# Moving the wait for the ring-priming DMAs from input loading to the expert loop, and splitting the normalised residual add between the scalar and vector engines

A Trainium2 kernel in raw Bass, reviewed for correctness before it was run.

## The reference

~~~python
import numpy as np
import jax
import jax.numpy as jnp
def _softmax(x, axis=-1):
    return jax.nn.softmax(x, axis=axis)
def _gelu(x):
    return jax.nn.gelu(x, approximate=True)
def _silu(x):
    return jax.nn.silu(x)
def _sigmoid(x):
    return jax.nn.sigmoid(x)
def _layernorm(x, axis=-1, eps=1e-05):
    m = jnp.mean(x, axis=axis, keepdims=True)
    v = jnp.var(x, axis=axis, keepdims=True)
    return (x - m) / jnp.sqrt(v + eps)
def _scatter_add(tgt, idx, src, axis=0):
    return tgt.at[idx].add(src)
def _segment_sum(src, seg, n):
    return jax.ops.segment_sum(src, seg, n)
kernel_name = 'mk_macaron_d2_jaxref_r8_182807'
def setup_inputs(seed: int=0):
    np.random.seed(seed)
    _w = jnp.asarray
    def _L0_attn_setup():
        import jax, jax.numpy as jnp
        from jax import lax
        import numpy as np
        B, S, D = (4, 256, 128)
        D_INNER, D_STATE, D_CONV = (256, 16, 4)
        def silu(v):
            return v * jax.nn.sigmoid(v)
        key = jax.random.key(seed)
        ks = jax.random.split(key, 7)
        return {'x': jax.random.normal(ks[0], (B, S, D), jnp.float32), 'w_in': jax.random.normal(ks[1], (D, 2 * D_INNER), jnp.float32) * 0.02, 'conv_w': jax.random.normal(ks[2], (D_INNER, 1, D_CONV), jnp.float32) * 0.1, 'conv_b': jax.random.normal(ks[3], (D_INNER,), jnp.float32) * 0.01, 'w_B': jax.random.normal(ks[4], (D_INNER, D_STATE), jnp.float32) * 0.02, 'w_C': jax.random.normal(ks[5], (D_STATE, D_INNER), jnp.float32) * 0.02, 'w_out': jax.random.normal(ks[6], (D_INNER, D), jnp.float32) * 0.02}
    _L0_attn_in = _L0_attn_setup()
    def _L0_ffn_setup():
        import jax, jax.numpy as jnp
        import numpy as np
        B, S, D, E, H, DO = (4, 256, 128, 8, 512, 128)
        TOP_K = 2
        LN_EPS = 1e-05
        key = jax.random.key(seed)
        ks = jax.random.split(key, 9)
        s = 0.02
        return {'x': jax.random.normal(ks[0], (B, S, D), dtype=jnp.float32), 'W1': jax.random.normal(ks[1], (E, D, H), dtype=jnp.float32) * s, 'b1': jnp.zeros((E, H), dtype=jnp.float32), 'W2': jax.random.normal(ks[2], (E, H, DO), dtype=jnp.float32) * s, 'b2': jnp.zeros((E, DO), dtype=jnp.float32), 'gate_W': jax.random.normal(ks[3], (D, E), dtype=jnp.float32) * s, 'shared_W': jax.random.normal(ks[4], (D, DO), dtype=jnp.float32) * s, 'shared_b': jnp.zeros((DO,), dtype=jnp.float32), 'gamma': jnp.ones((DO,), dtype=jnp.float32), 'beta': jnp.zeros((DO,), dtype=jnp.float32)}
    _L0_ffn_in = _L0_ffn_setup()
    def _L1_attn_setup():
        import jax, jax.numpy as jnp
        import numpy as np
        N_HEAD = 8
        HEAD = 64
        RATIO = 2
        DEG = 2
        N_EMBD = 128
        QKV = (RATIO + 2) * N_HEAD * HEAD
        def _rope(t):
            B, T, h, d = t.shape
            div = 2.0 * np.pi / float(T) ** (np.arange(0, d, 2, dtype=np.float32) / d)
            ang = jnp.arange(T, dtype=jnp.float32)[:, None] * jnp.asarray(div)[None, :]
            sin = jnp.repeat(jnp.sin(ang), 2, axis=-1)[None, :, None, :]
            cos = jnp.repeat(jnp.cos(ang), 2, axis=-1)[None, :, None, :]
            x1 = t[..., ::2]
            x2 = t[..., 1::2]
            rot = jnp.stack((-x2, x1), axis=-1).reshape(t.shape)
            return t * cos + rot * sin
        key = jax.random.key(seed)
        k1, k2, k3 = jax.random.split(key, 3)
        B, T = (1, 256)
        x = jax.random.normal(k1, (B, T, N_EMBD), dtype=jnp.float32)
        w_attn = jax.random.normal(k2, (N_EMBD, QKV + N_HEAD), dtype=jnp.float32) * N_EMBD ** (-0.5)
        w_proj = jax.random.normal(k3, (RATIO * N_HEAD * HEAD, N_EMBD), dtype=jnp.float32) * (RATIO * N_HEAD * HEAD) ** (-0.5)
        ln_w = jnp.ones((HEAD,), dtype=jnp.float32)
        return {'x': x, 'w_attn': w_attn, 'w_proj': w_proj, 'ln_w': ln_w}
    _L1_attn_in = _L1_attn_setup()
    def _L1_ffn_setup():
        import math
        import jax, jax.numpy as jnp
        import numpy as np
        NUM_EXPERTS = 8
        CAPACITY_FACTOR = 1.5
        key = jax.random.key(seed)
        ks = jax.random.split(key, 4)
        B, T, D, F, E = (4, 256, 128, 512, NUM_EXPERTS)
        scale = 0.02
        return {'x': jax.random.normal(ks[0], (B, T, D), dtype=jnp.float32), 'router_w': jax.random.normal(ks[1], (E, D), dtype=jnp.float32) * scale, 'w1': jax.random.normal(ks[2], (E, D, F), dtype=jnp.float32) * scale, 'b1': jnp.zeros((E, F), dtype=jnp.float32), 'w2': jax.random.normal(ks[3], (E, F, D), dtype=jnp.float32) * scale, 'b2': jnp.zeros((E, D), dtype=jnp.float32)}
    _L1_ffn_in = _L1_ffn_setup()
    _d = {'L0_attn_x': _L0_attn_in['x'], 'L0_attn_w_in': _L0_attn_in['w_in'], 'L0_attn_conv_w': _L0_attn_in['conv_w'], 'L0_attn_conv_b': _L0_attn_in['conv_b'], 'L0_attn_w_B': _L0_attn_in['w_B'], 'L0_attn_w_C': _L0_attn_in['w_C'], 'L0_attn_w_out': _L0_attn_in['w_out'], 'L0_ffn_W1': _L0_ffn_in['W1'], 'L0_ffn_b1': _L0_ffn_in['b1'], 'L0_ffn_W2': _L0_ffn_in['W2'], 'L0_ffn_b2': _L0_ffn_in['b2'], 'L0_ffn_gate_W': _L0_ffn_in['gate_W'], 'L0_ffn_shared_W': _L0_ffn_in['shared_W'], 'L0_ffn_shared_b': _L0_ffn_in['shared_b'], 'L0_ffn_gamma': _L0_ffn_in['gamma'], 'L0_ffn_beta': _L0_ffn_in['beta'], 'L1_attn_w_attn': _L1_attn_in['w_attn'], 'L1_attn_w_proj': _L1_attn_in['w_proj'], 'L1_attn_ln_w': _L1_attn_in['ln_w'], 'L1_ffn_router_w': _L1_ffn_in['router_w'], 'L1_ffn_w1': _L1_ffn_in['w1'], 'L1_ffn_b1': _L1_ffn_in['b1'], 'L1_ffn_w2': _L1_ffn_in['w2'], 'L1_ffn_b2': _L1_ffn_in['b2']}
    _x0 = _d['L0_attn_x']
    _d['L0_attn_x'] = jax.random.normal(jax.random.fold_in(jax.random.key(seed), 1), (8, 512, 128), dtype=_x0.dtype)
    del _x0
    return _d
def reference(L0_attn_x, L0_attn_w_in, L0_attn_conv_w, L0_attn_conv_b, L0_attn_w_B, L0_attn_w_C, L0_attn_w_out, L0_ffn_W1, L0_ffn_b1, L0_ffn_W2, L0_ffn_b2, L0_ffn_gate_W, L0_ffn_shared_W, L0_ffn_shared_b, L0_ffn_gamma, L0_ffn_beta, L1_attn_w_attn, L1_attn_w_proj, L1_attn_ln_w, L1_ffn_router_w, L1_ffn_w1, L1_ffn_b1, L1_ffn_w2, L1_ffn_b2):
    def _L0_attn_ref(x, w_in, conv_w, conv_b, w_B, w_C, w_out):
        import jax, jax.numpy as jnp
        from jax import lax
        import numpy as np
        B, S, D = (4, 256, 128)
        D_INNER, D_STATE, D_CONV = (256, 16, 4)
        def silu(v):
            return v * jax.nn.sigmoid(v)
        d_inner = conv_w.shape[0]
        d_conv = conv_w.shape[2]
        xz = x @ w_in
        xp, z = jnp.split(xz, 2, axis=-1)
        xc = lax.conv_general_dilated(xp.transpose(0, 2, 1), conv_w, window_strides=(1,), padding=[(d_conv - 1, 0)], dimension_numbers=('NCH', 'OIH', 'NCH'), feature_group_count=d_inner)
        xc = (xc + conv_b[None, :, None]).transpose(0, 2, 1)
        xc = silu(xc)
        h0 = jnp.zeros((xc.shape[0], w_B.shape[1]), xc.dtype)
        def step(h, xt):
            h = h * 0.9 + 0.1 * (xt @ w_B)
            return (h, h @ w_C)
        _, ys = lax.scan(step, h0, xc.transpose(1, 0, 2))
        y = ys.transpose(1, 0, 2) * silu(z)
        return y @ w_out
    def _L0_ffn_ref(x, W1, b1, W2, b2, gate_W, shared_W, shared_b, gamma, beta):
        import jax, jax.numpy as jnp
        import numpy as np
        B, S, D, E, H, DO = (4, 256, 128, 8, 512, 128)
        TOP_K = 2
        LN_EPS = 1e-05
        d = x.shape[-1]
        flat = x.reshape(-1, d)
        n_exp = gate_W.shape[-1]
        probs = jax.nn.softmax(flat @ gate_W, axis=-1)
        topk_w, topk_idx = jax.lax.top_k(probs, TOP_K)
        topk_w = topk_w / topk_w.sum(axis=-1, keepdims=True)
        combine = (jax.nn.one_hot(topk_idx, n_exp, dtype=flat.dtype) * topk_w[..., None]).sum(axis=1)
        out = 0.5 * jax.nn.gelu(flat @ shared_W + shared_b, approximate=False)
        for e in range(n_exp):
            h = jax.nn.gelu(flat @ W1[e] + b1[e], approximate=False)
            out = out + combine[:, e:e + 1] * (h @ W2[e] + b2[e])
        mean = out.mean(axis=-1, keepdims=True)
        var = ((out - mean) ** 2).mean(axis=-1, keepdims=True)
        out = (out - mean) * jax.lax.rsqrt(var + LN_EPS) * gamma + beta
        return out.reshape(*x.shape[:-1], out.shape[-1])
    def _L1_attn_ref(x, w_attn, w_proj, ln_w):
        import jax, jax.numpy as jnp
        import numpy as np
        N_HEAD = 8
        HEAD = 64
        RATIO = 2
        DEG = 2
        N_EMBD = 128
        QKV = (RATIO + 2) * N_HEAD * HEAD
        def _rope(t):
            B, T, h, d = t.shape
            div = 2.0 * np.pi / float(T) ** (np.arange(0, d, 2, dtype=np.float32) / d)
            ang = jnp.arange(T, dtype=jnp.float32)[:, None] * jnp.asarray(div)[None, :]
            sin = jnp.repeat(jnp.sin(ang), 2, axis=-1)[None, :, None, :]
            cos = jnp.repeat(jnp.cos(ang), 2, axis=-1)[None, :, None, :]
            x1 = t[..., ::2]
            x2 = t[..., 1::2]
            rot = jnp.stack((-x2, x1), axis=-1).reshape(t.shape)
            return t * cos + rot * sin
        B, T, C = x.shape
        h, d, r = (N_HEAD, HEAD, RATIO)
        hq = r * h
        qkvg = x @ w_attn
        q = qkvg[..., :hq * d].reshape(B, T, hq, d)
        k = qkvg[..., hq * d:(hq + h) * d].reshape(B, T, h, d)
        v = qkvg[..., (hq + h) * d:QKV].reshape(B, T, h, d)
        log_g = jax.nn.log_sigmoid(6.906768 + qkvg[..., QKV:])
        q = _rope(q)
        k = _rope(k)
        k = jnp.repeat(k, r, axis=2)
        v = jnp.repeat(v, r, axis=2)
        log_G = jnp.repeat(jnp.cumsum(log_g, axis=1), r, axis=2).transpose(0, 2, 1)
        scale = 1.0 / d ** 0.5
        s = jnp.einsum('bthd,bshd->bhts', q, k) * scale
        logits = DEG * jnp.log(jnp.abs(s) + 1e-30) + log_G[:, :, :, None] - log_G[:, :, None, :]
        mask = jnp.tril(jnp.ones((T, T), dtype=bool))
        logits = jnp.where(mask, logits, -jnp.inf)
        m = jax.lax.stop_gradient(jnp.max(logits, axis=-1, keepdims=True))
        a = jnp.exp(logits - m)
        if DEG % 2 == 1:
            a = a * jnp.sign(s)
        a = jnp.where(mask, a, 0.0)
        num = jnp.einsum('bhts,bshd->bthd', a, v)
        den = jnp.sum(a, axis=-1).transpose(0, 2, 1)
        y = num / (den[..., None] + 1e-06)
        mu = jnp.mean(y, axis=-1, keepdims=True)
        var = jnp.mean((y - mu) ** 2, axis=-1, keepdims=True)
        y = (y - mu) / jnp.sqrt(var + 1e-09) * ln_w
        return y.reshape(B, T, hq * d) @ w_proj
    def _L1_ffn_ref(x, router_w, w1, b1, w2, b2):
        import math
        import jax, jax.numpy as jnp
        import numpy as np
        NUM_EXPERTS = 8
        CAPACITY_FACTOR = 1.5
        B, T, D = x.shape
        E = router_w.shape[0]
        N = B * T
        C = max(math.ceil(CAPACITY_FACTOR * N / E), 1)
        x_flat = x.reshape(N, D)
        logits = x_flat @ router_w.T
        probs = jax.nn.softmax(logits, axis=-1)
        chosen_e = jnp.argmax(probs, axis=-1)
        chosen_p = jnp.max(probs, axis=-1)
        onehot = jax.nn.one_hot(chosen_e, E, dtype=jnp.float32)
        pos = jnp.take_along_axis(jnp.cumsum(onehot, axis=0), chosen_e[:, None], axis=1)[:, 0] - 1.0
        pos = pos.astype(jnp.int32)
        kept = pos < C
        pos_c = jnp.clip(pos, 0, C - 1)
        buf = jnp.zeros((E, C, D), dtype=x.dtype).at[chosen_e, pos_c].add(x_flat * kept[:, None].astype(x.dtype))
        h = jax.nn.gelu(jnp.einsum('ecd,edf->ecf', buf, w1) + b1[:, None, :], approximate=False)
        eo = jnp.einsum('ecf,efd->ecd', h, w2) + b2[:, None, :]
        y = eo[chosen_e, pos_c] * (chosen_p * kept.astype(x.dtype))[:, None]
        return y.reshape(B, T, D)
    x = L0_attn_x
    x = x + 0.5 * _L0_ffn_ref(_layernorm(x, axis=-1), L0_ffn_W1, L0_ffn_b1, L0_ffn_W2, L0_ffn_b2, L0_ffn_gate_W, L0_ffn_shared_W, L0_ffn_shared_b, L0_ffn_gamma, L0_ffn_beta)
    x = x + _L0_attn_ref(_layernorm(x, axis=-1), L0_attn_w_in, L0_attn_conv_w, L0_attn_conv_b, L0_attn_w_B, L0_attn_w_C, L0_attn_w_out)
    x = x + 0.5 * _L0_ffn_ref(_layernorm(x, axis=-1), L0_ffn_W1, L0_ffn_b1, L0_ffn_W2, L0_ffn_b2, L0_ffn_gate_W, L0_ffn_shared_W, L0_ffn_shared_b, L0_ffn_gamma, L0_ffn_beta)
    x = x + 0.5 * _L1_ffn_ref(_layernorm(x, axis=-1), L1_ffn_router_w, L1_ffn_w1, L1_ffn_b1, L1_ffn_w2, L1_ffn_b2)
    x = x + _L1_attn_ref(_layernorm(x, axis=-1), L1_attn_w_attn, L1_attn_w_proj, L1_attn_ln_w)
    x = x + 0.5 * _L1_ffn_ref(_layernorm(x, axis=-1), L1_ffn_router_w, L1_ffn_w1, L1_ffn_b1, L1_ffn_w2, L1_ffn_b2)
    return x
_drawn_inputs = setup_inputs
def setup_inputs(seed=0):
    import zlib
    import numpy as np
    out = dict(_drawn_inputs(seed))
    spreads = {'L0_ffn_b1': (0.0, 0.1),
     'L0_ffn_b2': (0.0, 0.1),
     'L0_ffn_shared_b': (0.0, 0.1),
     'L0_ffn_gamma': (1.0, 0.2),
     'L0_ffn_beta': (0.0, 0.1),
     'L1_attn_ln_w': (1.0, 0.2),
     'L1_ffn_b1': (0.0, 0.8),
     'L1_ffn_b2': (0.0, 0.8)}
    factors = {'L0_attn_w_in': 8.0,
     'L0_attn_conv_w': 8.0,
     'L0_attn_conv_b': 8.0,
     'L0_attn_w_B': 8.0,
     'L0_attn_w_C': 8.0,
     'L0_attn_w_out': 8.0,
     'L1_ffn_router_w': 6.651,
     'L1_ffn_w1': 8.0,
     'L1_ffn_w2': 8.0}
    for name, (base, spread) in spreads.items():
        noise = np.random.default_rng([zlib.crc32(name.encode()), seed]).standard_normal(out[name].shape)
        drawn = base * np.exp(spread * noise) if base else spread * noise
        out[name] = jnp.asarray(drawn.astype(out[name].dtype))
    for name, factor in factors.items():
        out[name] = (out[name] * factor).astype(out[name].dtype)
    return out
~~~

## The kernel before

This version passed the check below.

Parts that the change does not touch are left out, as marked.

~~~python
from contextlib import ExitStack
import concourse.bass as bass
from concourse import mybir
import numpy as np
F32 = mybir.dt.float32
BF16 = mybir.dt.bfloat16
I32 = mybir.dt.int32
F32R = mybir.dt.float32r
ALU = mybir.AluOpType
ACT = mybir.ActivationFunctionType
AX = mybir.AxisListType
P = 128
B, S, D = 8, 512, 128
N = B * S
NT = N // P
TB = S // P
E = 8
H = 512
HC = H // P
TOP_K = 2
CAPACITY = -(-3 * N // (2 * E))
LN_EPS = 1e-5
W1_AT, W2_AT, B2_AT, B1_AT = 0, H, H + HC * D, H + HC * D + D
EXPERT_W = B1_AT + HC
RING = 8
W_RING = 4
def ring_multiple(tiles):
    return -(-tiles // RING) * RING
SLOT_TILES_L0 = ring_multiple((TOP_K * N + E * (P - 1)) // P)
SLOT_TILES_L1 = ring_multiple((N + E * (P - 1)) // P)
FAR_AWAY = 1.0e6
DI, DS, DC = 256, 16, 4
IC = DI // P
KEEP, TAKE = 0.9, 0.1
KV, HD, RATIO = 8, 64, 2
QW, KW = RATIO * HD, HD
GROUP_W = QW + KW + HD
ROPE_W = QW + KW
GATE_BIAS = 6.906768
SCORE_SCALE = 2.0 ** 40
SCORE_MIN = 1e-30
DEN_EPS, HEAD_EPS = 1e-6, 1e-9
MASKED = -1.0e30
GATE_PARTS, GATE_PART = 3, 32
GATE_ROWS = GATE_PARTS * GATE_PART
SCORE_AT = {0: 0, 1: S, 3: S + 3 * P, 2: 2 * S}
SCORE_W = 2 * S + 2 * P
def block_at(i, j):
    return SCORE_AT[i] + (j - i) * P
class Counter:
    LEAD = 4
# ... lines 52 to 66 left out
class Net:
    def __init__(self, nc, ctx, dram):
# ... lines 69 to 73 left out
        self.ident = sb("ident", [P, P])
        self.mean = sb("mean", [P, NT])
        self.rstd = sb("rstd", [P, NT])
        self.shift = sb("shift", [P, NT])
        self.stats = sb("stats", [P, NT, 6])
        self.ln_tmp = sb("ln_tmp", [P, 4, NT])
        self.eps = sb("eps", [P, 1])
        self.gathered = [self.sem(f"gathered{u}", ctx) for u in range(RING)]
        self.scattered = [self.sem(f"scattered{u}", ctx) for u in range(RING)]
        self.laps = 0
        self.xn_rows = nc.dram_tensor("xn_rows", (N, D), F32, kind="Internal").ap()
        self.y_rows = nc.dram_tensor("y_rows", (TOP_K * N, D), F32, kind="Internal").ap()
    def sbuf(self, name, shape, dtype=F32, ctx=None):
        return (ctx or self.ctx).enter_context(self.nc.sbuf_tensor(name, shape, dtype))
    def psum(self, name, shape, ctx):
        return ctx.enter_context(self.nc.psum_tensor(name, shape, F32))
    def sem(self, name, ctx):
        if not any(ctx is c for c, _ in self.counting):
            numbers = []
            self.counting.append((ctx, numbers))
            ctx.callback(self.zero, numbers)
        handle = ctx.enter_context(self.nc.semaphore(name))
        [numbers for c, numbers in self.counting if c is ctx][0].append(handle.num)
        return handle
    def counters(self, names, prefix, ctx):
        found = {n: Counter(self.sem(f"{prefix}_{n}", ctx)) for n in names.split()}
        with self.nc.Block() as block:
            @block.sync
            def _(sp):
                for c in found.values():
                    sp.sem_inc(c.sem, Counter.LEAD)
        return found
    def zero(self, numbers):
        self.counting.pop()
        with self.nc.Block() as block:
            @block.sync
            def _(sp):
                left = sorted(numbers)
                while left:
                    n = next((k for k in range(len(left)) if left[k] != left[0] + k), len(left))
                    sp.sem_clear(range(left[0], left[0] + n))
                    left = left[n:]
def load_inputs(net, ctx):
    nc = net.nc
    loaded, made = net.sem("x_loaded", ctx), net.sem("ident_made", ctx)
    with nc.Block() as block:
        @block.sync
        def _(sp):
            sp.dma_start(net.x[:, :, :], net.dram["x"].rearrange("(t p) d -> p t d", p=P)).then_inc(loaded, 16)
            sp.wait_ge(loaded, 16)
        @block.gpsimd
        def _(pool):
            pool.memset(net.eps[:, :], LN_EPS)
            pool.memset(net.ident[:, :], 0.0).then_inc(made, 1)
            pool.wait_ge(made, 1)
            pool.affine_select(out=net.ident[:, :], in_=net.ident[:, :], compare_op=ALU.not_equal, fill=1.0,
                               base=0, pattern=[[-1, P]], channel_multiplier=1).then_inc(made, 1)
            pool.wait_ge(made, 2)
            for u in range(RING):
                pool.dma_start(net.y_rows[u:u + 1, :], net.ident[u:u + 1, :]).then_inc(net.scattered[u], 16)
            for u in range(RING):
                pool.wait_ge(net.scattered[u], 16)
def start_loads(net, loads, loaded):
    with net.nc.Block() as block:
        @block.sync
        def _(sp):
            for dst, src in loads:
                sp.dma_start(dst[:], net.dram[src]).then_inc(loaded, 16)
def layer_norm_stats(net, name, src=None):
    nc = net.nc
    with ExitStack() as ctx:
        step = net.sem(f"{name}_ln_step", ctx)
        var_ready = net.sem(f"{name}_var_ready", ctx)
        std_ready = net.sem(f"{name}_std_ready", ctx)
        var, std, diff, half = (net.ln_tmp[:, k, :] for k in range(4))
        with nc.Block() as block:
            @block.vector
            def _(dve):
                link = Chain(dve, step)
                if src is not None:
                    for t in range(NT):
                        last = dve.bn_stats(net.stats[:, t, :], src[:, t, :])
                    link(last)
                even, odd = net.stats[:, :, 1], net.stats[:, :, 4]
                link(dve.tensor_tensor(half, even, odd, ALU.add))
                link(dve.tensor_scalar(net.mean[:, :], half, 0.5, None, ALU.mult))
                link(dve.tensor_tensor(diff, even, odd, ALU.subtract))
                link(dve.tensor_tensor(diff, diff, diff, ALU.mult))
                link(dve.tensor_tensor(var, net.stats[:, :, 2], net.stats[:, :, 5], ALU.add))
                link(dve.tensor_scalar(diff, diff, 0.25, None, ALU.mult))
                dve.scalar_tensor_tensor(out=var, in0=var, scalar=1.0 / D, in1=diff,
                                         op0=ALU.mult, op1=ALU.add).then_inc(var_ready, 1)
                dve.wait_ge(std_ready, 1)
                link(dve.reciprocal(net.rstd[:, :], std))
                link(dve.scalar_tensor_tensor(out=net.shift[:, :], in0=net.mean[:, :], scalar=-1.0, in1=net.rstd[:, :],
                                              op0=ALU.mult, op1=ALU.mult))
            @block.scalar
            def _(act):
                act.wait_ge(var_ready, 1)
                act.activation(std, var, ACT.Sqrt, bias=net.eps[:, 0:1]).then_inc(std_ready, 1)
def mixture(net, name, layer, experts):
    nc, dram = net.nc, net.dram
    two = layer == 0
    choices = TOP_K if two else 1
# ... lines 178 to 181 left out
    with ExitStack() as ctx:
# ... lines 183 to 185 left out
        pre_sh = sb("pre_sh", [P, NT, rw])
        mixed = sb("mixed", [P, NT, D]) if two else None
        weight = sb("weight", [P, TOP_K, NT])
        row_of = sb("row_of", [P, tiles], I32)
# ... lines 190 to 194 left out
        meet_tokens(net, name, rw, pre_sh, shared_w, shared_b, w_loaded, store=True)
        route(net, name, layer, choices, tiles, cols, rw, pre_sh, mixed, weight, row_of, back_of, tile_expert)
        expert_tiles(net, name, tiles, experts, row_of, back_of, tile_expert)
        combine(net, name, layer, choices, mixed, weight)
def pipelined(engine, ahead, behind, steps):
    ahead(0, 0, 0)
# ... lines 201 to 206 left out
    behind(steps - 1, 1, steps // 2 - 1)
def meet_tokens(net, name, width, met, weights, bias, w_loaded, store=False, kept=None):
    nc, dram = net.nc, net.dram
    steps = NT // TB
    with ExitStack() as ctx:
# ... lines 212 to 217 left out
        with nc.Block() as block:
            @block.scalar
            def _(act):
                def normalise(n, u, lap):
# ... lines 222 to 224 left out
                    for t in range(TB):
                        at = bass.ds(n * TB + t, 1)
                        last = act.activation(xn[u][:, t, :], flat(net.x[:, at, :]), ACT.Identity,
                                              bias=net.shift[:, at], scale=net.rstd[:, at])
                    c["xn_ready"].by(last)
                def keep_turned(n, u, lap):
# ... lines 231 to 234 left out
            def _(dve):
# ... lines 236 to 239 left out
                def keep(n, u, lap):
                    c["met"].wait(dve, n + 1)
                    for h in range(2):
                        out = met[:, bass.ds(n * TB + 2 * h, 2), :]
                        ps = m_ps[u][:, h, 0:2 * width].rearrange("p (t w) -> p t w", t=2)
                        last = (dve.tensor_tensor(out, ps, bias[:, :].unsqueeze(1).broadcast_to([P, 2, width]), ALU.add)
                                if bias is not None else dve.tensor_copy(out, ps))
                    c["met_kept"].by(last)
                dve.wait_ge(w_loaded, 32 if bias is not None else 16)
                pipelined(dve, copy, keep, steps)
            @block.tensor
            def _(pe):
# ... lines 252 to 259 left out
                def meet(n, u, lap):
# ... lines 261 to 266 left out
                    c["met"].by(last)
                pe.wait_ge(w_loaded, 32 if bias is not None else 16)
                pipelined(pe, turn, meet, steps)
            if store:
                @block.sync
                def _(sp):
                    rows = net.xn_rows.rearrange("(n t p) d -> n p t d", t=TB, p=P)
                    for u in range(2):
                        sp.sem_inc(stored[u], 16)
                    with sp.Fori(0, steps // 2) as k:
                        for u in range(2):
                            n = k * 2 + u
                            c["xn_ready"].wait(sp, n + 1)
                            sp.dma_start(rows[bass.ds(n, 1)].rearrange("a p t d -> (a p) t d"), xn[u][:, :, :]
                                         ).then_inc(stored[u], 16)
                    for u in range(2):
                        sp.wait_ge(stored[u], 16 * (steps // 2) + 16)
def route(net, name, layer, choices, tiles, cols, rw, pre_sh, mixed, weight, row_of, back_of, tile_expert):
    nc = net.nc
    two = layer == 0
    G = 8
    with ExitStack() as ctx:
# ... lines 289 to 322 left out
        with nc.Block() as block:
# ... lines 324 to 340 left out
            def _(act):
                act.wait_ge(logits_ready, 1)
                act.activation(prob[:, :, :], prob[:, :, :], ACT.Exp).then_inc(exps_ready, 1)
                if two:
                    for t in range(0, NT, 8):
                        last = act.activation(mixed[:, t:t + 8, :], pre_sh[:, t:t + 8, 0:D], ACT.Gelu)
                    last.then_inc(shared_ready, 1)
                    act.wait_ge(shared_ready, 1)
                    for t in range(0, NT, 8):
                        act.activation(mixed[:, t:t + 8, :], mixed[:, t:t + 8, :], ACT.Copy, scale=0.5
                                       ).then_inc(shared_ready, 1)
            @block.tensor
# ... lines 353 to 367 left out
            def _(dve):
                link = Chain(dve, step)
                dve.wait_ge(made, 8)
                logits = pre_sh[:, :, rw - E:rw]
                over_e = lambda a: a.unsqueeze(2).broadcast_to([P, NT, E])
                link(dve.tensor_reduce(row[:, :], logits, AX.X, ALU.max))
                dve.tensor_tensor(prob[:, :, :], logits, over_e(row[:, :]), ALU.subtract).then_inc(logits_ready, 1)
                dve.wait_ge(exps_ready, 1)
                link(dve.tensor_reduce(row[:, :], prob[:, :, :], AX.X, ALU.add))
                link(dve.reciprocal(row[:, :], row[:, :]))
                link(dve.tensor_tensor(prob[:, :, :], prob[:, :, :], over_e(row[:, :]), ALU.mult))
                prefer = preference[:, :].unsqueeze(1).broadcast_to([P, NT, E])
                for c in range(choices):
                    link(dve.tensor_reduce(best[c][:, :], prob[:, :, :], AX.X, ALU.max))
# ... lines 382 to 405 left out
                link(dve.tensor_copy(counts[:, 0, :], so_far[:, :, NT - 1]))
                link(dve.tensor_tensor(so_far[:, :, :], so_far[:, :, :], by_expert[:, :, :], ALU.subtract))
                link(dve.tensor_tensor(rank[:, :, :], cnt_ps[:, 0, :].rearrange("p (t e) -> p t e", e=E),
                                       so_far[:, :, :].rearrange("p e t -> p t e"), ALU.add))
# ... lines 410 to 414 left out
                link(dve.tensor_tensor_scan(counts[:, 2, :], ones[:, 0:E], counts[:, 1, :], 0.0, ALU.mult, ALU.add))
                link(dve.tensor_tensor(counts[:, 3, :], counts[:, 2, :], counts[:, 1, :], ALU.subtract))
                link(dve.tensor_scalar(counts[:, 3, :], counts[:, 3, :], float(P), None, ALU.mult))
                if not two:
# ... lines 419 to 424 left out
                link(dve.tensor_tensor(rank[:, :, :], rank[:, :, :],
                                       counts[:, 3, :].unsqueeze(1).broadcast_to([P, NT, E]), ALU.add))
                for c in range(choices):
                    link(dve.tensor_tensor(big[:, :, :], rank[:, :, :], pick[c][:, :, :], ALU.mult))
# ... lines 429 to 437 left out
                for r in range(cols // G):
# ... lines 439 to 441 left out
                    link(dve.tensor_tensor(hi_hot[r % 2][:, :, :],
                                           column_b[:, 0:tiles].unsqueeze(1).broadcast_to([P, G, tiles]),
                                           hi_lo[:, 0, at].unsqueeze(2).broadcast_to([P, G, tiles]), ALU.is_equal))
                    for g in range(G):
                        dve.tensor_scalar(lo_hot[r % 2][:, g, :], column_b[:, :],
                                          hi_lo[:, 1, r * G + g:r * G + g + 1], None, ALU.is_equal)
                    dve.tensor_tensor(hi_ids[r % 2][:, :, 0, :], hi_hot[r % 2][:, :, :],
                                      column_id[:, at].unsqueeze(2).broadcast_to([P, G, tiles]), ALU.mult)
                    last = dve.tensor_scalar(hi_ids[r % 2][:, :, 1, :], hi_hot[r % 2][:, :, :], place[:, 0:1], None,
                                             ALU.mult)
                    last.then_inc(hots_ready, 1)
                link(dve.tensor_tensor(ends[:, :, :], column[:, 0:tiles].unsqueeze(2).broadcast_to([P, tiles, E]),
                                       counts[:, 2, :].unsqueeze(1).broadcast_to([P, tiles, E]), ALU.is_ge))
                link(dve.tensor_reduce(table[:, 0, :], ends[:, :, :], AX.X, ALU.add))
                link(dve.tensor_scalar(tile_expert[:, :], table[0:1, 0, :], float(E - 1), None, ALU.min))
# ... lines 457 to 460 left out
                link(dve.tensor_scalar(table[:, 2, :], full, 0.0, 1.0e6, ALU.is_lt, ALU.mult))
                link(dve.tensor_tensor(back_of[:, :], full, table[:, 2, :], ALU.add))
                link(dve.tensor_scalar(table[:, 2, :], full, float(N), float(-N), ALU.is_ge, ALU.mult))
                link(dve.tensor_tensor(table[:, 3, :], full, table[:, 2, :], ALU.add))
                link(dve.tensor_scalar(row_of[:, :], table[:, 3, :], 0.0, None, ALU.max))
def expert_tiles(net, name, tiles, experts, row_of, back_of, tile_expert):
    nc = net.nc
    R = RING
    trips = tiles // R
    with ExitStack() as ctx:
        sb = lambda n, s, d=F32: net.sbuf(f"{name}_{n}", s, d, ctx)
        xg = [sb(f"xg{u}", [P, D]) for u in range(R)]
        xg_t = [sb(f"xg_t{u}", [P, P]) for u in range(2)]
        wb = [sb(f"wb{u}", [P, EXPERT_W]) for u in range(W_RING)]
        hid = [sb(f"hid{u}", [P, HC, P]) for u in range(2)]
        ys = [sb(f"ys{u}", [P, D]) for u in range(R)]
        row_ix = [sb(f"row_ix{u}", [P, 1], I32) for u in range(R)]
        back_ix = [sb(f"back_ix{u}", [P, 1], I32) for u in range(R)]
        t_ps = [net.psum(f"{name}_gt_ps{u}", [P, 512], ctx) for u in range(2)]
        h_ps = [net.psum(f"{name}_h_ps{u}", [P, HC, P], ctx) for u in range(2)]
        y_ps = [net.psum(f"{name}_y_ps{u}", [P, 512], ctx) for u in range(2)]
        gathered, scattered = net.gathered, net.scattered
        gathered_before, scattered_before = 16 * net.laps, 16 * (net.laps + 1)
        net.laps += trips
        passed = net.sem(f"{name}_passed", ctx)
        c = net.counters("row_ix_ready turned xt_ready w_ready h_ready act_ready y_ready y_kept",
                         f"{name}_e", ctx)
        with nc.Block() as block:
            @block.gpsimd
            def _(pool):
                def gather(u):
                    pool.indirect_dma_start(xg[u][:, :], None, net.xn_rows,
                                            bass.IndirectOffsetOnAxis(ap=row_ix[u][:, :], axis=0)
                                            ).then_inc(gathered[u], 16)
                def scatter(u):
                    pool.indirect_dma_start(net.y_rows, bass.IndirectOffsetOnAxis(ap=back_ix[u][:, :], axis=0),
                                            ys[u][:, :], None, bounds_check=TOP_K * N - 1, oob_is_err=False
                                            ).then_inc(scattered[u], 16)
                def until(counter, count):
                    counter.wait(pool, count)
                    pool.sem_inc(passed, 1)
                for u in range(R):
                    c["row_ix_ready"].wait(pool, u + 1)
                    gather(u)
                with pool.Fori(0, trips - 1) as k:
                    for u in range(R):
                        j = k * R + u
                        until(c["row_ix_ready"], j + (R + 1))
                        gather(u)
                        until(c["y_kept"], j + 1)
                        scatter(u)
                for u in range(R):
                    j = tiles - R + u
                    until(c["y_kept"], j + 1)
                    scatter(u)
                for u in range(R):
                    pool.wait_ge(scattered[u], 16 * trips + scattered_before)
            @block.vector
            def _(dve):
                def weights(j, r):
                    e = dve.value_load(tile_expert[0:1, bass.ds(j, 1)], min_val=0, max_val=E - 1)
                    c["w_ready"].by(dve.tensor_copy(wb[r][:, :], flat(experts.weights[:, bass.ds(e, 1), :])))
                def next_rows(j, r):
                    c["turned"].wait(dve, j + 1)
                    c["row_ix_ready"].by(dve.tensor_copy(row_ix[r][:, :], row_of[:, bass.ds(j + R, 1)]))
                def keep(lap, j, r):
                    dve.wait_ge(scattered[r], 16 * lap + scattered_before)
                    dve.tensor_copy(back_ix[r][:, :], back_of[:, bass.ds(j, 1)])
                    c["y_ready"].wait(dve, j + 1)
                    c["y_kept"].by(dve.tensor_tensor(ys[r][:, :], y_ps[r % 2][:, 0:D], wb[r % W_RING][:, B2_AT:B2_AT + D],
                                                     ALU.add))
                for r in range(R):
                    c["row_ix_ready"].by(dve.tensor_copy(row_ix[r][:, :], row_of[:, r:r + 1]))
                dve.wait_ge(experts.loaded, 16)
                for r in range(W_RING - 1):
                    weights(r, r)
                with dve.Fori(0, trips - 1) as k:
                    for r in range(R):
                        j = k * R + r
                        c["y_kept"].wait(dve, j)
                        weights(j + (W_RING - 1), (r + W_RING - 1) % W_RING)
                        next_rows(j, r)
                        keep(k, j, r)
                for j in range(tiles - R, tiles):
                    if j + W_RING - 1 < tiles:
# ... lines 546 to 549 left out
            def _(act):
# ... lines 551 to 554 left out
                def gelu(j, r):
                    c["h_ready"].wait(act, j + 1)
                    c["y_ready"].wait(act, j - 1)
                    for k in range(HC):
                        last = act.activation(hid[r % 2][:, k, :], h_ps[r % 2][:, k, :], ACT.Gelu,
                                              bias=wb[r % W_RING][:, B1_AT + k:B1_AT + k + 1])
                    c["act_ready"].by(last)
                turn_copy(0, 0)
# ... lines 563 to 574 left out
            def _(pe):
# ... lines 576 to 603 left out
                for j in range(tiles - R, tiles):
# ... lines 605 to 608 left out
                    output(j, j % R)
def combine(net, name, layer, choices, mixed, weight):
    nc, dram = net.nc, net.dram
    two = layer == 0
    steps, rings = NT // TB, 4
    with ExitStack() as ctx:
        sb = lambda n, s, d=F32: net.sbuf(f"{name}_{n}", s, d, ctx)
        yl = [sb(f"yl{u}", [P, choices, TB, D]) for u in range(rings)]
        norm_w = sb("norm_w", [P, 2, D])
        loaded = [net.sem(f"{name}_y_loaded{u}", ctx) for u in range(rings)]
        w_loaded, halved = net.sem(f"{name}_norm_w_loaded", ctx), net.sem(f"{name}_w_halved", ctx)
        c = net.counters("first_added used beta_added measured", f"{name}_c", ctx)
        rows = net.y_rows.rearrange("(c n t p) d -> n c p t d", c=TOP_K, t=TB, p=P)
        with nc.Block() as block:
            @block.sync
            def _(sp):
                if two:
                    sp.dma_start(norm_w[:, :, :], dram["l0_norm_w"]).then_inc(w_loaded, 16)
                for n in range(steps):
                    u = n % rings
                    c["used"].wait(sp, n + 1 - rings)
                    for k in range(choices):
                        sp.dma_start(yl[u][:, k, :, :], rows[n, k]).then_inc(loaded[u], 16)
            if two:
                @block.gpsimd
                def _(pool):
                    pool.wait_ge(w_loaded, 16)
                    pool.tensor_scalar(norm_w[:, :, :], norm_w[:, :, :], 0.5, None, ALU.mult).then_inc(halved, 1)
                    pool.wait_ge(halved, 1)
                    c["beta_added"].by(pool.tensor_tensor(net.x[:, :, :], net.x[:, :, :], norm_w[:, 1, :].unsqueeze(1)
                                                          .broadcast_to([P, NT, D]), ALU.add))
            @block.vector
            def _(dve):
                for n in range(steps):
                    u = n % rings
                    dve.wait_ge(loaded[u], 16 * choices * (n // rings + 1))
                    tiles = range(n * TB, (n + 1) * TB)
                    if not two:
                        for t in tiles:
                            last = dve.scalar_tensor_tensor(
                                out=net.x[:, t, :], in0=yl[u][:, 0, t % TB, :], scalar=weight[:, 0, t:t + 1],
                                in1=net.x[:, t, :], op0=ALU.mult, op1=ALU.add)
                        c["used"].by(last)
                        continue
                    for t in tiles:
                        last = dve.scalar_tensor_tensor(
                            out=mixed[:, t, :], in0=yl[u][:, 0, t % TB, :], scalar=weight[:, 0, t:t + 1],
                            in1=mixed[:, t, :], op0=ALU.mult, op1=ALU.add)
                    c["first_added"].by(last)
                    c["first_added"].wait(dve, n + 1)
                    for t in tiles:
                        last = dve.scalar_tensor_tensor(
                            out=mixed[:, t, :], in0=yl[u][:, 1, t % TB, :], scalar=weight[:, 1, t:t + 1],
                            in1=mixed[:, t, :], op0=ALU.mult, op1=ALU.add)
                    c["used"].by(last)
                    c["used"].wait(dve, n + 1)
                    for t in tiles:
                        last = dve.bn_stats(net.stats[:, t, :], mixed[:, t, :])
                    c["measured"].by(last)
                c["used"].wait(dve, steps)
                if two:
                    c["measured"].wait(dve, steps)
                    c["beta_added"].wait(dve, 1)
        if two:
            add_normalised(net, name, mixed, norm_w)
def add_normalised(net, name, mixed, norm_w):
    nc = net.nc
    layer_norm_stats(net, f"{name}_out")
    with ExitStack() as ctx:
        centred, added = (net.sem(f"{name}_{n}", ctx) for n in ("centred", "added"))
        with nc.Block() as block:
            @block.vector
            def _(dve):
                def centre(n):
                    for t in range(n * TB, (n + 1) * TB):
                        last = dve.scalar_tensor_tensor(
                            out=mixed[:, t, :], in0=mixed[:, t, :], scalar=net.mean[:, t:t + 1], in1=norm_w[:, 0, :],
                            op0=ALU.subtract, op1=ALU.mult)
                    last.then_inc(centred, 1)
                def add(n):
                    dve.wait_ge(centred, n + 1)
                    for t in range(n * TB, (n + 1) * TB):
                        last = dve.scalar_tensor_tensor(
                            out=net.x[:, t, :], in0=mixed[:, t, :], scalar=net.rstd[:, t:t + 1], in1=net.x[:, t, :],
                            op0=ALU.mult, op1=ALU.add)
                    last.then_inc(added, 1)
                centre(0)
                for n in range(NT // TB):
                    if n + 1 < NT // TB:
                        centre(n + 1)
                    add(n)
def mamba(net):
    nc, dram = net.nc, net.dram
    with ExitStack() as ctx:
        sb = lambda n, s, d=F32: net.sbuf(f"mb_{n}", s, d, ctx)
        w_in = sb("w_in", [P, 2 * DI])
        w_out = sb("w_out", [P, IC, D])
        w_b = sb("w_b", [P, IC, DS])
        w_c = sb("w_c", [DS, DI])
        conv_w = sb("conv_w", [P, IC, DC])
        conv_b = sb("conv_b", [P, IC])
        keep = sb("keep", [DS, S])
        xn = [sb(f"xn{u}", [P, TB, D]) for u in range(2)]
        xt = [sb(f"xt{u}", [P, S]) for u in range(2)]
        xp = [sb(f"xp{u}", [P, IC, S + DC - 1]) for u in range(2)]
        conv = [sb(f"conv{u}", [P, IC, S]) for u in range(2)]
        xc = [sb(f"xc{u}", [P, IC, S]) for u in range(2)]
        gate = [sb(f"gate{u}", [P, IC, S]) for u in range(2)]
        taken = [sb(f"taken{u}", [DS, S]) for u in range(2)]
        state = [sb(f"state{u}", [DS, S]) for u in range(2)]
        gated = [sb(f"gated{u}", [P, IC, S]) for u in range(2)]
        t_ps = net.psum("mb_t_ps", [P, S], ctx)
        z_ps = net.psum("mb_z_ps", [P, 2 * IC, S], ctx)
        u_ps = net.psum("mb_u_ps", [P, S], ctx)
        y_ps = net.psum("mb_y_ps", [P, IC, S], ctx)
        loads = [(w_in, "w_in"), (w_out, "w_out"), (w_b, "w_b"), (w_c, "w_c"), (conv_w, "conv_w"), (conv_b, "conv_b")]
        w_loaded, padded = net.sem("mb_w_loaded", ctx), net.sem("mb_padded", ctx)
        start_loads(net, loads, w_loaded)
        layer_norm_stats(net, "mb", net.x)
        c = net.counters("xn_ready turned xt_ready xz_ready xp_ready gate_ready conv_step conv_ready xc_ready u_ready "
                         "taken_ready state_ready y_ready gated_ready o_ready added", "mb", ctx)
        def steps_of(engine, step):
            step(-2, 0)
            step(-1, 1)
            with engine.Fori(0, B // 2 - 1) as k:
                for u in range(2):
                    step(k * 2 + u, u)
            step(B - 2, 0)
            step(B - 1, 1)
        def there(s):
            return not isinstance(s, int) or 0 <= s < B
        with nc.Block() as block:
# ... lines 741 to 746 left out
            def _(dve):
                def normalise(b, u):
                    c["turned"].wait(dve, b - 1)
                    for t in range(TB):
                        at = b * TB + t
                        last = dve.tensor_scalar(xn[u][:, t, :], flat(net.x[:, bass.ds(at, 1), :]),
                                                 net.mean[:, bass.ds(at, 1)], net.rstd[:, bass.ds(at, 1)],
                                                 ALU.subtract, ALU.mult)
                    c["xn_ready"].by(last)
                def convolve(b, u, ch):
# ... lines 757 to 780 left out
                def add(b):
                    c["o_ready"].wait(dve, b + 1)
                    rows = net.x[:, bass.ds(b * TB, TB), :]
                    c["added"].by(dve.tensor_tensor(rows, rows, y_ps[:, 0, :].rearrange("p (t d) -> p t d", t=TB),
                                                    ALU.add))
                def step(s, u):
# ... lines 787 to 802 left out
            def _(act):
# ... lines 804 to 815 left out
                def silu_conv(b, u, ch):
                    c["conv_ready"].wait(act, b * IC + (ch + 1))
                    c["u_ready"].wait(act, b - 1)
                    c["xc_ready"].by(act.activation(xc[u][:, ch, :], conv[u][:, ch, :], ACT.Silu,
                                                    bias=conv_b[:, ch:ch + 1]))
                def take(b, u):
                    c["u_ready"].wait(act, b + 1)
                    c["state_ready"].wait(act, b - 1)
                    c["taken_ready"].by(act.activation(taken[u][:, :], u_ps[0:DS, :], ACT.Copy, scale=TAKE))
                def step(s, u):
                    if there(s + 2):
# ... lines 827 to 839 left out
            def _(pe):
# ... lines 841 to 861 left out
                def read_states(b, u):
                    c["state_ready"].wait(pe, b + 1)
                    c["added"].wait(pe, b)
                    for ch in range(IC):
                        last = pe.matmul(y_ps[:, ch, :], w_c[:, ch * P:(ch + 1) * P], state[u][:, :],
# ... lines 867 to 914 left out
def gate_sums(net, held, xt_all, neg_gate_all, gate_all):
    nc = net.nc
    with ExitStack() as ctx:
# ... lines 918 to 935 left out
        with nc.Block() as block:
# ... lines 937 to 948 left out
            def _(act):
                act.wait_ge(exp_in, 1)
                act.activation(e[:, :, :], e[:, :, :], ACT.Exp).then_inc(exp_done, 1)
                act.wait_ge(exp_done, 1)
                act.activation(e[:, :, :], e[:, :, :], ACT.Ln, bias=ones[:, 0:1]).then_inc(ln_done, 1)
                for b in range(B):
                    act.wait_ge(row_turned, b + 1)
                    act.activation(gate_all[:, b * S:(b + 1) * S], row_ps[b % 2][:, :], ACT.Copy).then_inc(row_kept, 1)
            @block.vector
            def _(dve):
# ... lines 959 to 964 left out
                dve.scalar_tensor_tensor(out=gate[:, :, :], in0=gate[:, :, :], scalar=0.0, in1=e[:, :, :],
                                         op0=ALU.min, op1=ALU.subtract).then_inc(log_ready, 1)
                dve.wait_ge(summed, 1)
                link(dve.tensor_copy(total[:, :, :, :].rearrange("p b t h -> p (b t h)"), sum_ps[:, 1, :]))
# ... lines 969 to 974 left out
                for z in range(GATE_PARTS):
                    part = parts[:, :, z * GATE_PART:z * GATE_PART + KV]
                    link(dve.tensor_copy(part_b[:, :, :], rest[:, :, :]))
                    link(dve.tensor_copy(part, part_b[:, :, :]))
                    link(dve.tensor_tensor(rest[:, :, :], rest[:, :, :], part, ALU.subtract))
                dve.sem_inc(sums_ready, 1)
                link(dve.tensor_scalar(neg_gate_all[:, 0:NT, :], sums[:, :, :], -1.0, None, ALU.mult))
# ... lines 982 to 996 left out
def attend(net, held, xt_all, neg_gate_all, gate_all):
    nc, dram = net.nc, net.dram
    with ExitStack() as ctx:
# ... lines 1000 to 1038 left out
        with nc.Block() as block:
# ... lines 1040 to 1051 left out
            def _(dve):
# ... lines 1053 to 1057 left out
                link(dve.tensor_scalar(v_mean[:, :], v_mean[:, :], 1.0 / HD, None, ALU.mult))
                link(dve.tensor_tensor(values, values, v_mean[:, :].unsqueeze(2).broadcast_to([P, KV, HD]), ALU.subtract))
                link(dve.tensor_copy(select_b[:, :, :], select[:, :, :]))
                link(dve.tensor_scalar(w_proj[:, :, :], w_proj[:, :, :], ln_w[:, 0:1], HD ** 0.5, ALU.mult, ALU.mult))
        by_sequence = "xt_set gates_set out_ready added "
        by_head = ("projected rope_ab roped k_products k_rotated kv_ready q_turned q_rounded k_turned k_rounded k_ready spread decay_off masked "
                   "decay_ready eps_added rstd_ready y_ready y_turned y_copied ")
# ... lines 1065 to 1070 left out
        with nc.Block() as block:
# ... lines 1072 to 1263 left out
            def _(pe):
# ... lines 1265 to 1279 left out
                def spread(b, g):
# ... lines 1281 to 1284 left out
                    if g == 1:
                        c["added"].wait(pe, b)
                    pe_spread = pe.matmul(g_ps[:, :], select_b[:, g % KV, :], gate_row[:, :], start=True, stop=False,
                                          skip_group_check=True)
# ... lines 1289 to 1399 left out
def rope_tables():
# ... lines 1401 to 1403 left out
    sin = np.repeat(np.sin(angle), 2, 1) * np.tile([-1.0, 1.0], HD // 2)
    place = lambda z: np.tile(z, (1, RATIO + 1)).reshape(TB, P, ROPE_W).transpose(1, 0, 2).astype(np.float32)
    return place(cos), place(sin)
def lay_out(i):
    i = {k: np.asarray(v) for k, v in i.items()}
    def experts(w1, b1, w2, b2):
# ... lines 1410 to 1414 left out
        return out
    def rows(v):
        return np.ascontiguousarray(np.broadcast_to(v, (P,) + v.shape))
    a = {"x": i["L0_attn_x"].reshape(N, D)}
# ... lines 1419 to 1435 left out
    a["ln_w"] = np.tile(i["L1_attn_ln_w"], RATIO)[:, None]
# ... lines 1437 to 1442 left out
def build(nc, arrays):
    dram = {n: nc.dram_tensor(f"in_{n}_dram", v.shape, F32, kind="ExternalInput").ap() for n, v in arrays.items()}
    out = nc.dram_tensor("out_dram", (B, S, D), F32, kind="ExternalOutput").ap()
# ... lines 1446 to 1455 left out
~~~

## The change

The eight small DMAs that bring each `scattered[u]` to its starting count no longer have an explicit wait in the input-loading block. The gpsimd queue's explicit wait for them now stands where the expert loop is about to gather and scatter. In `add_normalised` the scalar engine applies the mean and reciprocal deviation as one `Identity` activation per tile. The vector engine then needs only two wide instructions per group of four tiles, a multiply by gamma and an add into `net.x`, pipelined one group ahead.

~~~diff
--- before.py
+++ after.py
@@ -130,10 +130,8 @@
                                base=0, pattern=[[-1, P]], channel_multiplier=1).then_inc(made, 1)
             pool.wait_ge(made, 2)
             for u in range(RING):
                 pool.dma_start(net.y_rows[u:u + 1, :], net.ident[u:u + 1, :]).then_inc(net.scattered[u], 16)
-            for u in range(RING):
-                pool.wait_ge(net.scattered[u], 16)
 def start_loads(net, loads, loaded):
     with net.nc.Block() as block:
         @block.sync
         def _(sp):
@@ -499,8 +497,10 @@
                 def until(counter, count):
                     counter.wait(pool, count)
                     pool.sem_inc(passed, 1)
                 for u in range(R):
+                    pool.wait_ge(scattered[u], scattered_before)
+                for u in range(R):
                     c["row_ix_ready"].wait(pool, u + 1)
                     gather(u)
                 with pool.Fori(0, trips - 1) as k:
                     for u in range(R):
@@ -674,29 +674,32 @@
 def add_normalised(net, name, mixed, norm_w):
     nc = net.nc
     layer_norm_stats(net, f"{name}_out")
     with ExitStack() as ctx:
-        centred, added = (net.sem(f"{name}_{n}", ctx) for n in ("centred", "added"))
+        normed, scaled, added = (net.sem(f"{name}_{n}", ctx) for n in ("normed", "scaled", "added"))
         with nc.Block() as block:
+            @block.scalar
+            def _(act):
+                for n in range(NT // TB):
+                    for t in range(n * TB, (n + 1) * TB):
+                        last = act.activation(mixed[:, t, :], mixed[:, t, :], ACT.Identity,
+                                              bias=net.shift[:, t:t + 1], scale=net.rstd[:, t:t + 1])
+                    last.then_inc(normed, 1)
             @block.vector
             def _(dve):
-                def centre(n):
-                    for t in range(n * TB, (n + 1) * TB):
-                        last = dve.scalar_tensor_tensor(
-                            out=mixed[:, t, :], in0=mixed[:, t, :], scalar=net.mean[:, t:t + 1], in1=norm_w[:, 0, :],
-                            op0=ALU.subtract, op1=ALU.mult)
-                    last.then_inc(centred, 1)
+                gamma = norm_w[:, 0, :].unsqueeze(1).broadcast_to([P, TB, D])
+                def scale(n):
+                    rows = mixed[:, n * TB:(n + 1) * TB, :]
+                    dve.wait_ge(normed, n + 1)
+                    dve.tensor_tensor(rows, rows, gamma, ALU.mult).then_inc(scaled, 1)
                 def add(n):
-                    dve.wait_ge(centred, n + 1)
-                    for t in range(n * TB, (n + 1) * TB):
-                        last = dve.scalar_tensor_tensor(
-                            out=net.x[:, t, :], in0=mixed[:, t, :], scalar=net.rstd[:, t:t + 1], in1=net.x[:, t, :],
-                            op0=ALU.mult, op1=ALU.add)
-                    last.then_inc(added, 1)
-                centre(0)
+                    rows = net.x[:, n * TB:(n + 1) * TB, :]
+                    dve.wait_ge(scaled, n + 1)
+                    dve.tensor_tensor(rows, rows, mixed[:, n * TB:(n + 1) * TB, :], ALU.add).then_inc(added, 1)
+                scale(0)
                 for n in range(NT // TB):
                     if n + 1 < NT // TB:
-                        centre(n + 1)
+                        scale(n + 1)
                     add(n)
 def mamba(net):
     nc, dram = net.nc, net.dram
     with ExitStack() as ctx:
~~~

## The check

The check is the build for the chip, then a run in the instruction-level simulator with its race detector on. The run must end, and the outputs must be finite and agree with the reference within bounds. The ways it can end:

A. it passes
B. a data race: two accesses to the same memory (SBUF, PSUM or DRAM) that nothing orders, a PSUM bank conflict among them
C. a semaphore race: a wait that different increments can meet, or an increment or clear that is not ordered with a wait and can change what the wait sees
D. deadlock or hang: instructions wait on each other for ever, whether the build finds the cycle, the simulator stops, or the run times out
E. NaN or inf turns up in an output or on the way
F. wrong values: finite, but they differ from the reference by more than the check allows
G. a read of memory that was never written or still holds another tile's data, or an access out of bounds
H. the build refuses the kernel: no space, an operand or instruction that the hardware rules do not allow, or a check of the builder such as low-precision accumulation
I. the chip stops the program with an error

## The review, before the run

**Priming DMAs.** `load_inputs` still issues `pool.dma_start(net.y_rows[u:u + 1, :], net.ident[u:u + 1, :])` for eight rows, now without a wait in that block. The DMAs read `net.ident` after `pool.wait_ge(made, 2)`. Every later use of `ident` in the visible code is a read, so a read still in flight harms nothing. They write rows 0 to 7 of `y_rows`. The next writers of those rows are the scatters in `expert_tiles`, which can hit any row from any ring position. One position's own semaphore would therefore not be enough, as far as the waits on `scattered` go. The new loop waits for all eight `scattered[u]` on the same queue before any gather or scatter, which orders all of them. `combine` reads `y_rows` only after that block.

**Counts on `scattered`.**
- On the first call `net.laps` is 0, so `scattered_before` is 16, which is exactly one DMA.
- Layer 0 has 72 slot tiles, hence 9 trips. The call ends at 16 * 9 + 16 = 160, and the next call's `scattered_before` is 16 * (9 + 1) = 160.
- Layer 1 has 40 tiles, hence 5 trips, and the same identity holds.
- `scattered_before` is taken before `net.laps += trips`, so the wait uses the old value. On later calls it is already met by the closing wait of the previous call.
- The vector engine's first `dve.wait_ge(scattered[r], 16 * lap + scattered_before)` also needs 16. The scatter that raises the count to 32 needs `y_kept`, which follows that wait, so two different increments cannot meet one wait.
- `scattered` lives in the outer context, so clearing `made` and `loaded` does not touch it.
- On the sync queue, a DMA left open across a Block is already the habit of `start_loads`.

**`add_normalised`, scalar side.** The activation computes rstd * mixed + shift, and `layer_norm_stats` sets shift to -mean * rstd. Shift is the last vector instruction of the earlier block. Scalar reads it across that block's end and the block that clears semaphores. `meet_tokens` already reads `net.shift` and `net.rstd` from the scalar engine with no semaphore of its own. `mixed` was last written by vector in `combine`, also a closed block. The in-place output has the same access pattern as the input, and no tile depends on another.

**Scalar to vector.** `normed` rises once per four tiles, on the last activation. The scalar queue is strict FIFO, and `c["xn_ready"].by(last)` uses the same form. There are 32 / 4 = 8 increments, and `scale(n)` waits for n + 1 up to 8. While vector works on group n, scalar writes only later groups, so the slices are disjoint. Scalar waits for nothing, so no cycle exists.

**Vector to vector.** The order is scale(0), scale(1), add(0), ..., scale(7), add(6), add(7). `add(n)` waits for `scaled` at n + 1. Only vector increments it, in order, so that count means group n is finished. `added` is never waited on, as before, and all three semaphores are cleared after the block.

**Residual and weights.** Gpsimd adds the halved beta to all of `net.x` in `combine`, and vector waits for `beta_added` there. The halving of `norm_w` is ordered by `halved` and that same chain. `norm_w` stays allocated because the call is inside `combine`'s context.

**Shapes.** The gamma operand is `[P, TB, D]` with a broadcast middle dimension, the idiom already used for beta. Both inputs start at partition 0, and no PSUM is involved.

**Numerics.** Algebraically this is the old result, with 0.5 * gamma multiplied last. The cancellation moves from x - mean to x * rstd + shift, at fp32 rounding level. A near tie in a later router could flip on this, but the old version carried rounding of the same size.

The least trusted place is the cross-engine read of `net.shift` and `net.rstd`, which rests on the Block boundary alone. Existing code relies on the same boundary.

A 92%, B 2%, C 2%, D 1%, E 0.3%, F 2%, G 0.3%, H 0.3%, I 0.1%

Forecast: A

## The result

The version passed the check.

## Which parts matter

Each of these was run through the same check:

- the change without its part at lines 134 to 135 (from `for u in range(RING):`) of the kernel before: passed the check
- the change without its part at lines 503 to 503 (from `c["row_ix_ready"].wait(pool, u + 1)`) of the kernel before: passed the check
- the change without its part at lines 678 to 698 (from `centred, added = (net.sem(f"{name}_{n}", ctx) for n in ("centred", "ad`) of the kernel before: passed the check

## Why

**Priming DMAs.** `load_inputs` issues eight row copies, each with `.then_inc(net.scattered[u], 16)`, and no longer has an explicit wait for them. They read `net.ident` after `pool.wait_ge(made, 2)`, and no visible line writes `ident` again. The next writers of `y_rows` are the scatters. In the new version the gpsimd queue runs `pool.wait_ge(scattered[u], scattered_before)` for all eight positions before its first gather, so every scatter comes after every priming copy.

**Counts.** Layer 0 has 72 tiles and 9 trips, layer 1 has 40 tiles and 5 trips. Over the four calls `net.laps` is 0, 9, 18 and 23 when `scattered_before` is taken, which gives 16, 160, 304 and 384. Each call ends with `pool.wait_ge(scattered[u], 16 * trips + scattered_before)`, that is 160, 304, 384 and 464. So on the later calls the new wait is already met when it is reached.

A small slip would have been to take `scattered_before` after `net.laps += trips`. The first call would then wait for 160 with only 16 posted. That wait stands first on the gpsimd queue in that block, the scatters that would raise the count stand later on the same queue, and the queue would never move (not run).

**What the runs say about these two parts.** With the old wait kept as well, the check passed. With the old wait gone and the new one left out, it also passed. So the check does not need the new wait.

These explicit waits remain without it: `dve.wait_ge(scattered[r], 16 * lap + scattered_before)` precedes each `y_kept`, and `until(c["y_kept"], j + 1)` precedes each scatter. Of the `scattered` counts, these waits put position 0's first scatter behind `scattered[0]` alone, not behind those of the copies into rows 1 to 7. The runs do not show whether the detector compares those accesses, whether something left out orders them, or whether that scatter touches those rows at all.

**`add_normalised`.** The scalar engine rewrites `mixed` in place with `bias=net.shift[:, t:t + 1], scale=net.rstd[:, t:t + 1]`. `shift` is built as minus mean times rstd, so this equals (mixed - mean) * rstd. Using `net.mean` as the bias would have given wrong values (not run).

`last.then_inc(normed, 1)` fires 8 times, once per four tiles, and `scale(n)` waits for `n + 1`. While vector scales group n, scalar writes only later groups. Without that wait the two engines would touch the same slice with nothing between them (not run).

`add(n)` waits for `scaled` at `n + 1`, raised only by vector's own multiplies in order. The wait has a reason although both instructions sit on one engine: the Trainium skill, "VectorE: DVE Perf Modes", says the pipeline drain does not make a read after write on the same engine safe. The same page reports that one Vector instruction in between, which this order also has, removed the stale read where it was measured; the change was not run without the wait.

`mixed`, `mean`, `rstd` and `shift` were last written in earlier Blocks. The order there rests on the Block boundary, as, in the printed lines, it already does for scalar's reads of `net.shift` in `meet_tokens`. The old body of this function under the rest of the change passed too, so the moved wait does not depend on the new body.

**Numerics.** Algebraically the result is the same; the roundings differ. The check accepted it; no run shows the size of the difference.

## On a chip

A pass does not show when the priming copies land on a chip. The Trainium skill, "DMA: Bandwidth & Descriptors", says that DMAs on one queue are not ordered and that only the full completion count shows the data has landed; the version as changed waits for that count on all eight semaphores, while the run without that wait leaves the question open for a chip. Whether the new split of work is faster was not run.

## The review in hindsight

The forecast was right. Two steps decided it: working the counts through `net.laps` (16 on the first call, 160 at its end and at the next start), and showing that the scatter which would raise a count to 32 comes after the vector wait for 16. For `add_normalised`, following `normed` and `scaled` group by group closed the new hand-over between the engines.

The runs do not confirm one sentence: "One position's own semaphore would therefore not be enough." What speaks for it is the explicit waits on `scattered` taken by themselves: without the eight waits position 0's first scatter would wait, of these semaphores and in the printed lines, for `scattered[0]` alone, through vector. Yet the run without the eight waits passed, so the wait is a guard that this check does not demand.

The numerics paragraph says the old version "carried rounding of the same size". It gives no figure for the mean against the deviation, and no run supplies one.

## What to carry to other kernels

When a wait is moved from where DMAs are issued to where their target is next used, recompute its threshold on every call, and confirm that nothing standing behind the wait on the same queue has to raise the count. List every later reader and writer of the target, and every later writer of the source, and check that each is ordered after all of the DMAs it can overlap, because being on one queue does not order a later DMA's read or write after an earlier DMA's write. When a step moves to another engine, give each group its own count on its last instruction, after checking that the engine completes its instructions in order, and keep the wait between dependent instructions that remain on one engine. A guard without which the check still passes is not thereby shown to be useless.
